# DLRM tower: embedding gathers, pairwise feature products, normalisations and a top MLP

A Trainium2 kernel in raw Bass, and a series of changes to it. Each change is traced through the code, then its result is given.

The kernel processes 512 samples in four groups of 128, each group holding 13 pairs of embedding tiles. Pool gathers rows into `emb`; PE transposes and projects each pair through three rotating `TU` tensors, combines the result into `PY` and forms Gram products in `PZ`, while the scalar and vector engines normalise between these stages. The vector engine's `stack` rearranges one half of `gram` into `zn`, `zr` and `zx`, and `merge` shuffles and selects before the flat layer. The flat layer and the three MLP layers share the single PSUM tensor `PF`. PE, the scalar engine and the vector engine each run their own unrolled loop of 78 steps, and semaphore counts order every handover between engines.

## The inputs

The reference program's inputs, by name, type and shape:

~~~text
r_dense_t: float32 [512, 256]
ids: int32 [512, 26]
tbl_0: float32 [1250, 64]
tbl_1: float32 [12500, 64]
tbl_2: float32 [12500, 64]
tbl_3: float32 [1250, 64]
tbl_4: float32 [12500, 64]
tbl_5: float32 [1250, 64]
tbl_6: float32 [1250, 64]
tbl_7: float32 [1000, 64]
tbl_8: float32 [1250, 64]
tbl_9: float32 [1250, 64]
tbl_10: float32 [1000, 64]
tbl_11: float32 [1250, 64]
tbl_12: float32 [1250, 64]
tbl_13: float32 [1000, 64]
tbl_14: float32 [1000, 64]
tbl_15: float32 [125000, 64]
tbl_16: float32 [125000, 64]
tbl_17: float32 [1000, 64]
tbl_18: float32 [12500, 64]
tbl_19: float32 [1250, 64]
tbl_20: float32 [1250, 64]
tbl_21: float32 [1000, 64]
tbl_22: float32 [125000, 64]
tbl_23: float32 [12500, 64]
tbl_24: float32 [12500, 64]
tbl_25: float32 [1000, 64]
W_top1: float32 [768, 512]
b_top1: float32 [512]
W_top2: float32 [512, 256]
b_top2: float32 [256]
W_top3: float32 [256, 1]
L0_rec_Wd: float32 [128, 256]
L0_rec_gd: float32 [128]
L0_rec_bd: float32 [128]
L0_rec_Ws: float32 [128, 64]
L0_rec_gs: float32 [128]
L0_rec_bs: float32 [128]
L0_rec_Wsi: float32 [32, 26]
L0_rec_gsi: float32 [32]
L0_rec_bsi: float32 [32]
L0_rec_Wl: float32 [512, 528]
L0_rec_gl: float32 [512]
L0_rec_bl: float32 [512]
~~~

## The kernel

This version passes the check below.

~~~python
from contextlib import ExitStack
import numpy as np
import concourse.bass as bass
from concourse import mybir
ALU = mybir.AluOpType
ACT = mybir.ActivationFunctionType
AX_X = mybir.AxisListType.X
F32 = mybir.dt.float32
BF16 = mybir.dt.bfloat16
I32 = mybir.dt.int32
P = 128
EPS = 1e-5
B = 512
NF = 26
D = 64
E = 128
PR = 32
DENSE = 256
OUT = 512
KEPT = 384
H1 = 512
H2 = 256
GROUP = 128
NG = B // GROUP
TILES = GROUP * NF // P
PAIRS = TILES // 2
HALF = TILES // 2
QS = 16
QUARTERS = GROUP // QS
ITEMS = PR + 2
SLOTS = QS // 2
NZ = GROUP // 2
KC = PR // 8
ROW_ONE, ROW_S, ROW_XS = 32, 64, 96
ROWS_X = ROW_XS + 1
def span(tile):
    k = tile % HALF
    return P * k // NF, (P * k + P - 1) // NF
SPANS = [span(k)[1] - span(k)[0] + 1 for k in range(HALF)]
AT = [sum(SPANS[:k]) for k in range(HALF)]
NSPAN = sum(SPANS)
def pieces(tile):
    lo, hi = span(tile)
    base = (tile // HALF) * (HALF * P // NF)
    out = []
    for q in range(QUARTERS):
        a, b = max(base + lo, QS * q), min(base + hi, QS * q + QS - 1)
        if a <= b:
            out.append((q, (a - QS * q) * PR, (b - a + 1) * PR, (AT[tile % HALF] + a - base - lo) * PR))
    return out
LAST_PAIR = [((QS * NF * (q + 1) - 1) // P) // 2 for q in range(QUARTERS)]
FIRST_TILE = [QS * NF * q // P for q in range(QUARTERS)]
STEPS = NG * PAIRS
T_AHEAD, U_AHEAD = 4, 2
NORM_LAG, GRAM_LAG, COPY_LAG = 1, 2, 3
def due(step, lag):
    g, j = divmod(step - lag, PAIRS)
    return [(g, q) for q in range(QUARTERS) if LAST_PAIR[q] == j and 0 <= g < NG]
def gram_entry(p, k):
    i, c = p % PR, 4 * k + p // PR
    return None if i == c else (i, c) if i > c else (PR - 1 - i, PR - 1 - c)
PARTS = [(h, r) for h in range(2) for r in range(4)]
NTU, NPY = 3, 3
def wait_if_any(eng, semaphore, value):
    if value > 0:
        eng.wait_ge(semaphore, value)
def dlrm_tower(nc, t):
    ctx = ExitStack()
    with ctx:
        def sb(name, shape, dt=F32):
            return ctx.enter_context(nc.sbuf_tensor(name, shape, dt))
        def pb(name, shape):
            return ctx.enter_context(nc.psum_tensor(name, shape, F32))
        def sem(name):
            return ctx.enter_context(nc.semaphore(name))
        index_parts = sb("index_parts", [P, NG * TILES + HALF], I32)
        ids, bases = index_parts[:, 0:NG * TILES], index_parts[:, NG * TILES:]
        rows_at = sb("rows_at", [P, NG * TILES // HALF, HALF], I32)
        emb = sb("emb", [P, NG * TILES, D])
        embT = sb("embT", [P, PAIRS, P])
        proj = sb("proj", [P, PAIRS, 2, E])
        junk = sb("junk", [P, 2, E])
        u_ms = sb("u_ms", [P, PAIRS, 2])
        u_sd = sb("u_sd", [P, PAIRS, 2])
        u_r = sb("u_r", [P, PAIRS, 2])
        ysq = sb("ysq", [P, 2, QS, PR])
        y_ms = sb("y_ms", [P, QUARTERS, QS])
        y_sd = sb("y_sd", [P, QUARTERS, QS])
        y_r = sb("y_r", [P, QUARTERS, QS])
        T = sb("T", [P, GROUP, ITEMS])
        gram = sb("gram", [2 * PR, 2, ITEMS, NZ])
        zn = sb("zn", [P, KC, 2, NZ])
        zr = sb("zr", [P, KC, 2, NZ])
        zx = sb("zx", [P, 2, NZ])
        f_bn = sb("f_bn", [P, 6])
        f_mv = sb("f_mv", [P, 2])
        f_sd = sb("f_sd", [P, 1])
        f_r = sb("f_r", [P, 1])
        znorm = sb("znorm", [P, KEPT])
        zT = sb("zT", [P, KEPT // P, GROUP])
        h1 = sb("h1", [P, H1 // P, GROUP])
        h2 = sb("h2", [P, H2 // P, GROUP])
        y_row = sb("y_row", [1, B])
        wbd = sb("wbd", [P, NSPAN, PR])
        proj_w = sb("proj_w", [P, P + 2 * E])
        ident = proj_w[:, 0:P]
        wsT = proj_w[:, P:].rearrange("p (t e) -> p t e", t=2)
        comb_w = sb("comb_w", [P, HALF * PR + NSPAN + E + 2])
        wsi_rows = comb_w[:, 0:HALF * PR].rearrange("p (k c) -> p k c", c=PR)
        in_span = comb_w[:, HALF * PR:HALF * PR + NSPAN]
        gs_b = comb_w[:, HALF * PR + NSPAN:HALF * PR + NSPAN + E]
        gdbd = comb_w[:, HALF * PR + NSPAN + E:]
        wsi_m = sb("wsi_m", [P, HALF])
        ws_m = sb("ws_m", [P, 2])
        bias9 = sb("bias9", [9, E + PR])
        sel9 = sb("sel9", [9, 3, E + PR])
        part = sb("part", [9, 3, E + PR], BF16)
        rest = sb("rest", [9, 2, E + PR])
        chosen = sb("chosen", [9, 3, E + PR])
        acc9 = sb("acc9", [9, E + PR])
        bias_l = sb("bias_l", [9, E], BF16)
        bias_r = sb("bias_r", [9, QS, PR], BF16)
        wdT = sb("wdT", [P, DENSE // P, E])
        wd_m = sb("wd_m", [P, DENSE // P])
        denseT = sb("denseT", [P, DENSE // P, B])
        xsq = sb("xsq", [P, NG, E])
        x_ms = sb("x_ms", [P, NG])
        x_sd = sb("x_sd", [P, NG])
        x_r = sb("x_r", [P, NG])
        x_rows = sb("x_rows", [P, NG, E])
        xT = sb("xT", [P, B])
        xs = sb("xs", [P, NG, 2, NZ])
        wl = sb("wl", [P, KC, OUT])
        wlx = sb("wlx", [PR, OUT])
        wl5 = sb("wl5", [P, OUT])
        gb = sb("gb", [P, 4, KC])
        gg = sb("gg", [P, 4, KC])
        sel = sb("sel", [P, 2, KC, PR])
        fold = sb("fold", [P, KC, ROWS_X])
        fold_b = sb("fold_b", [P, KC, PR])
        foldx = sb("foldx", [PR, ROWS_X])
        gbsi = sb("gbsi", [PR, 2])
        mask = sb("mask", [P, KC], I32)
        glbl = sb("glbl", [P, 2, KEPT // P])
        w1 = sb("w1", [P, (KEPT + DENSE) // P, H1])
        b1 = sb("b1", [P, H1 // P])
        w2 = sb("w2", [P, H1 // P, H2])
        b2 = sb("b2", [P, H2 // P])
        w3 = sb("w3", [P, H2 // P])
        ones = sb("ones", [P, 9])
        eps = sb("eps", [P, 1])
        warm = sb("warm", [P, 1])
        TU = [pb(f"tu{i}", [P, 512]) for i in range(NTU)]
        PY = [pb(f"py{i}", [P, QS, PR]) for i in range(NPY)]
        PZ = pb("pz", [P, 512])
        PZv = PZ[:, 0:SLOTS * ITEMS].rearrange("p (b c) -> p b c", c=ITEMS)
        PF = pb("pf", [P, 512])
        l_ids = sem("l_ids")
        l_proj = sem("l_proj")
        l_comb = sem("l_comb")
        l_nine = sem("l_nine")
        l_dense = sem("l_dense")
        l_late = sem("l_late")
        rows_ready = sem("rows_ready")
        gathered = [sem(f"gathered{pair}") for pair in range(STEPS)]
        consts_ready = sem("consts_ready")
        t_done = sem("t_done")
        u_done = sem("u_done")
        y_done = sem("y_done")
        z_done = sem("z_done")
        f_done = sem("f_done")
        tz_done = sem("tz_done")
        m1_done = sem("m1_done")
        m2_done = sem("m2_done")
        m3_done = sem("m3_done")
        x_done = sem("x_done")
        sc_done = sem("sc_done")
        sc_ready = sem("sc_ready")
        xs_done = sem("xs_done")
        xt_done = sem("xt_done")
        w5_done = sem("w5_done")
        embT_ready = sem("embT_ready")
        u_ms_ready = sem("u_ms_ready")
        u_sd_ready = sem("u_sd_ready")
        ysq_ready = sem("ysq_ready")
        y_sd_ready = sem("y_sd_ready")
        xcol_ready = sem("xcol_ready")
        gram_ready = sem("gram_ready")
        f_sd_ready = sem("f_sd_ready")
        zT_ready = sem("zT_ready")
        h1_ready = sem("h1_ready")
        h2_ready = sem("h2_ready")
        y_ready = sem("y_ready")
        x_ms_ready = sem("x_ms_ready")
        xT_ready = sem("xT_ready")
        x_sd_ready = sem("x_sd_ready")
        xs_ready = sem("xs_ready")
        zx_xs_ready = sem("zx_xs_ready")
        wl5_ready = sem("wl5_ready")
        dve_setup = sem("dve_setup")
        wsT_ready = sem("wsT_ready")
        wbd_ready = sem("wbd_ready")
        wsi_ready = sem("wsi_ready")
        wd_ready = sem("wd_ready")
        bias_ready = sem("bias_ready")
        x_r_ready = sem("x_r_ready")
        x_rows_ready = sem("x_rows_ready")
        wl_ready = sem("wl_ready")
        fold_ready = sem("fold_ready")
        u_r_ready = sem("u_r_ready")
        proj_ready = sem("proj_ready")
        y_ms_ready = sem("y_ms_ready")
        y_r_ready = sem("y_r_ready")
        T_ready = sem("T_ready")
        f_bn_ready = sem("f_bn_ready")
        f_mv_ready = sem("f_mv_ready")
        f_r_ready = sem("f_r_ready")
        znorm_ready = sem("znorm_ready")
        stacked = sem("stacked")
        turned = sem("turned")
        merged = sem("merged")
        stored = sem("stored")
        block = ctx.enter_context(nc.Block())
        @block.sync
        def _(sp):
            sp.dma_start(index_parts[:, :], t["index_parts"]).then_inc(l_ids, 16)
            sp.dma_start(proj_w[:, :], t["proj_w"]).then_inc(l_proj, 16)
            sp.dma_start(bias9[:, 0:E], t["bs"].partition_broadcast(9)).then_inc(l_nine, 16)
            sp.dma_start(sel9[:, :, :], t["sel9"]).then_inc(l_nine, 16)
            sp.wait_ge(gathered[0], 32)
            for dst, src in ((wl, "wl"), (wlx, "wlx"), (gb, "gb"), (sel, "sel"), (gbsi, "gbsi"), (mask, "mask"),
                             (glbl, "glbl"), (w1, "w1"), (b1, "b1"), (w2, "w2"), (b2, "b2"), (w3, "w3")):
                sp.dma_start(dst[tuple(slice(None) for _ in dst.shape)], t[src]).then_inc(l_late, 16)
            sp.wait_ge(y_ready, NG)
            sp.dma_start(t["out"].rearrange("b one -> one b"), y_row[:, :]).then_inc(stored, 16)
            sp.wait_ge(stored, 16)
        @block.gpsimd
        def _(pool):
            pool.memset(eps[:, :], EPS).then_inc(consts_ready, 1)
            pool.memset(ones[:, :], 1.0).then_inc(consts_ready, 1)
            pool.wait_ge(l_ids, 16)
            def gather(tiles):
                for k in tiles:
                    pool.indirect_dma_start(
                        emb[:, k, :], None, t["tables"],
                        bass.IndirectOffsetOnAxis(ap=rows_at[:, k // HALF, k % HALF:k % HALF + 1], axis=0),
                    ).then_inc(gathered[k // 2], 16)
            pool.tensor_tensor(rows_at[:, :, :], ids.rearrange("p (h k) -> p h k", k=HALF),
                               bases.unsqueeze(1).to_broadcast([P, NG * TILES // HALF, HALF]),
                               ALU.add).then_inc(rows_ready, 1)
            pool.wait_ge(rows_ready, 1)
            gather(range(HALF))
            pool.memset(T[:, :, PR + 1:PR + 2], 1.0).then_inc(consts_ready, 1)
            pool.memset(fold[:, :, :], 0.0).then_inc(consts_ready, 1)
            pool.memset(foldx[:, :], 0.0).then_inc(consts_ready, 1)
            pool.memset(zx[:, :, :], 0.0).then_inc(consts_ready, 1)
            pool.wait_ge(consts_ready, 6)
            pool.memset(zx[ROW_ONE:ROW_ONE + 1, :, :], 1.0).then_inc(consts_ready, 1)
            pool.wait_ge(consts_ready, 7)
            gather(range(HALF, NG * TILES))
        @block.tensor
        def _(pe):
            def transposes(g, j):
                pe.wait_ge(gathered[g * PAIRS + j], 32)
                wait_if_any(pe, proj_ready, g * PAIRS + j + 1 - NTU)
                pe.transpose(TU[(PAIRS * g + j) % NTU][:, 0:P], emb[:, g * TILES + 2 * j:g * TILES + 2 * j + 2, :].rearrange("p t d -> p (t d)"),
                             ident).then_inc(t_done, 1)
            def project(g, j):
                pe.wait_ge(embT_ready, g * PAIRS + j + 1)
                pe.matmul(TU[(PAIRS * g + j) % NTU][:, P:P + 2 * E], embT[:, j, :], proj_w[:, P:],
                          start=True, stop=True).then_inc(u_done, 1)
            def combine(g, j):
                pe.wait_ge(proj_ready, g * PAIRS + j + 1)
                for tile in (2 * j, 2 * j + 1):
                    if g == 0 and tile < HALF:
                        pe.wait_ge(wbd_ready, tile + 1)
                    for q, col, n, at in pieces(tile):
                        if tile == FIRST_TILE[q]:
                            wait_if_any(pe, T_ready, g * QUARTERS + q + 1 - NPY)
                            pe.matmul(PY[(QUARTERS * g + q) % NPY][:, :, :].rearrange("p b c -> p (b c)"), bias_l[:, :],
                                      bias_r[:, :, :].rearrange("p b c -> p (b c)"),
                                      start=True, stop=False, skip_group_check=True)
                        mm = pe.matmul(PY[(QUARTERS * g + q) % NPY][:, :, :].rearrange("p b c -> p (b c)")[:, col:col + n],
                                       proj[:, j, tile % 2, :],
                                       wbd[:, :, :].rearrange("p b c -> p (b c)")[:, at:at + n],
                                       start=False, stop=col + n == QS * PR, skip_group_check=True)
                mm.then_inc(y_done, 1)
            def gram_products(g, q):
                pe.wait_ge(T_ready, g * QUARTERS + q + 1)
                if q == 0:
                    pe.wait_ge(xcol_ready, g + 1)
                wait_if_any(pe, gram_ready, g * QUARTERS + q)
                for s in range(QS):
                    h, b = s % 2, s // 2
                    of = T[:, QS * q + s, 0:ITEMS]
                    mm = pe.matmul(PZ[PR * h:PR * h + PR, ITEMS * b:ITEMS * (b + 1)], of[:, 0:PR], of,
                                   start=True, stop=True)
                mm.then_inc(z_done, 1)
            def flat_layer(g, chunks):
                for k in chunks:
                    if k == 0:
                        pe.wait_ge(merged, g + 1)
                        pe.wait_ge(zx_xs_ready, g + 1)
                        wait_if_any(pe, y_ready, g)
                        if g == 0:
                            pe.wait_ge(wl5_ready, 1)
                            pe.wait_ge(wl_ready, KC)
                    if k < KC:
                        mm = pe.matmul(PF[:, :], zn[:, k, :, :].rearrange("p h b -> p (h b)"), wl[:, k, :],
                                       start=(k == 0), stop=False)
                    else:
                        pe.matmul(PF[:, :], zx[0:ROWS_X, :, :].rearrange("p h b -> p (h b)"), wl5[0:ROWS_X, :],
                                  start=False, stop=True).then_inc(f_done, 1)
            def z_transposes(g):
                pe.wait_ge(znorm_ready, g + 1)
                for c in range(KEPT // P):
                    mm = pe.transpose(PF[:, P * c:P * c + P], znorm[:, P * c:P * c + P], ident)
                mm.then_inc(tz_done, 1)
            def mlp1(g, columns):
                pe.wait_ge(zT_ready, g + 1)
                for m in columns:
                    for n, c in enumerate((3, 4, 0, 1, 2)):
                        rhs = zT[:, c, :] if c < 3 else denseT[:, c - 3, bass.ds(g * GROUP, GROUP)]
                        mm = pe.matmul(PF[:, P * m:P * m + P], w1[:, c, P * m:P * m + P], rhs,
                                       start=(n == 0), stop=(n == 4))
                mm.then_inc(m1_done, 1)
            def mlp2(g):
                pe.wait_ge(h1_ready, g + 1)
                for m in range(H2 // P):
                    for c in range(H1 // P):
                        mm = pe.matmul(PF[:, P * m:P * m + P], w2[:, c, P * m:P * m + P], h1[:, c, :],
                                       start=(c == 0), stop=(c == H1 // P - 1))
                mm.then_inc(m2_done, 1)
            def mlp3(g):
                pe.wait_ge(h2_ready, g + 1)
                for c in range(H2 // P):
                    mm = pe.matmul(PF[0:1, 0:GROUP], w3[:, c:c + 1], h2[:, c, :],
                                   start=(c == 0), stop=(c == H2 // P - 1))
                mm.then_inc(m3_done, 1)
            def last_layers(g, since):
                if since == 8:
                    flat_layer(g, (0, 1))
                if since == 9:
                    flat_layer(g, (2, 3))
                if since == 10:
                    flat_layer(g, (4,))
                if since == 12:
                    z_transposes(g)
                if since == 14:
                    mlp1(g, (0, 1))
                if since == 15:
                    mlp1(g, (2, 3))
                if since == 17:
                    mlp2(g)
                if since == 19:
                    mlp3(g)
            def bias_sums():
                pe.wait_ge(wsi_ready, 1)
                pe.matmul(PZ[0:9, 0:PR], ones[0:NF, :], wsi_rows[0:NF, 0, :], start=True, stop=True).then_inc(sc_done, 1)
            def x_projected():
                pe.wait_ge(wd_ready, 1)
                pe.wait_ge(l_dense, 32)
                for g in range(NG):
                    for c in range(DENSE // P):
                        mm = pe.matmul(PF[:, E * g:E * g + E], denseT[:, c, GROUP * g:GROUP * (g + 1)], wdT[:, c, :],
                                       start=(c == 0), stop=(c == DENSE // P - 1))
                mm.then_inc(x_done, 1)
            def x_transposes():
                pe.wait_ge(x_rows_ready, 1)
                for g in range(NG):
                    mm = pe.transpose(PF[:, GROUP * g:GROUP * (g + 1)], x_rows[:, g, :], ident)
                mm.then_inc(xt_done, 1)
            def x_sums():
                pe.wait_ge(xT_ready, 1)
                pe.matmul(PF[0:1, :], ones[:, 0:1], xT[:, :], start=True, stop=True).then_inc(xs_done, 1)
            def folded_weights():
                pe.wait_ge(fold_ready, 1)
                pe.wait_ge(xs_ready, 1)
                for k in range(KC):
                    pe.matmul(PF[0:ROWS_X, :], fold[:, k, :], wl[:, k, :], start=(k == 0), stop=False)
                pe.matmul(PF[0:ROWS_X, :], foldx[:, :], wlx[:, :], start=False, stop=True).then_inc(w5_done, 1)
            pe.wait_ge(consts_ready, 2)
            pe.wait_ge(l_proj, 16)
            bias_sums()
            transposes(0, 0)
            pe.wait_ge(wsT_ready, 1)
            project(0, 0)
            x_projected()
            transposes(0, 1)
            project(0, 1)
            pe.wait_ge(bias_ready, 1)
            for pair in range(2, T_AHEAD):
                transposes(0, pair)
            for step in range(STEPS + 2 * PAIRS):
                g, j = divmod(step, PAIRS)
                if step < STEPS:
                    combine(g, j)
                if step + U_AHEAD < STEPS:
                    project(*divmod(step + U_AHEAD, PAIRS))
                if step + T_AHEAD < STEPS:
                    transposes(*divmod(step + T_AHEAD, PAIRS))
                if step == 0:
                    x_transposes()
                if step == 3:
                    x_sums()
                if step == 8:
                    folded_weights()
                for group, quarter in due(step, GRAM_LAG):
                    gram_products(group, quarter)
                for group in range(NG):
                    last_layers(group, step - PAIRS * (group + 1))
        @block.scalar
        def _(act):
            act.dma_start(comb_w[:, :], t["comb_w"]).then_inc(l_comb, 16)
            act.dma_start(wdT[:, :, :], t["wdT"]).then_inc(l_dense, 16)
            act.dma_start(denseT[:, :, :], t["denseT"]).then_inc(l_dense, 16)
            def embT_copy(g, j):
                act.wait_ge(t_done, g * PAIRS + j + 1)
                act.activation(embT[:, j, :], TU[(PAIRS * g + j) % NTU][:, 0:P], ACT.Copy).then_inc(embT_ready, 1)
            def u_spread(g, j):
                act.wait_ge(u_done, g * PAIRS + j + 1)
                for i in range(2):
                    a = act.activation(junk[:, i, :], TU[(PAIRS * g + j) % NTU][:, P + E * i:P + E * (i + 1)], ACT.Square,
                                       scale=float(E) ** -0.5, accum_out=u_ms[:, j, i:i + 1])
                a.then_inc(u_ms_ready, 1)
                act.wait_ge(u_ms_ready, g * PAIRS + j + 1)
                act.activation(u_sd[:, j, :], u_ms[:, j, :], ACT.Sqrt, bias=eps[:, :]).then_inc(u_sd_ready, 1)
            def y_square(g, q):
                act.wait_ge(y_done, g * PAIRS + LAST_PAIR[q] + 1)
                act.activation(ysq[:, q % 2, :, :], PY[(QUARTERS * g + q) % NPY][:, :, :], ACT.Square,
                               scale=float(PR) ** -0.5).then_inc(ysq_ready, 1)
            def y_spread(g, q):
                act.wait_ge(y_ms_ready, g * QUARTERS + q + 1)
                act.activation(y_sd[:, q, :], y_ms[:, q, :], ACT.Sqrt, bias=eps[:, :]).then_inc(y_sd_ready, 1)
            def gram_copy(g, q):
                act.wait_ge(z_done, g * QUARTERS + q + 1)
                wait_if_any(act, stacked, g - 1)
                act.activation(gram[:, g % 2, :, SLOTS * q:SLOTS * (q + 1)], PZv[0:2 * PR].rearrange("p b c -> p c b"),
                               ACT.Copy).then_inc(gram_ready, 1)
            def x_columns(g):
                wait_if_any(act, z_done, g * QUARTERS)
                act.activation(T[:, :, PR], xT[:, bass.ds(g * GROUP, GROUP)], ACT.Copy).then_inc(xcol_ready, 1)
            def last_layers(g, since):
                if since == 3:
                    wait_if_any(act, f_done, g)
                    act.activation(zx[ROW_XS:ROW_XS + 1, :, :].rearrange("p h b -> p (h b)"),
                                   xs[ROW_XS:ROW_XS + 1, g, :, :].rearrange("p h b -> p (h b)"),
                                   ACT.Copy).then_inc(zx_xs_ready, 1)
                if since == 11:
                    act.wait_ge(f_mv_ready, g + 1)
                    act.activation(f_sd[:, :], f_mv[:, 1:2], ACT.Sqrt, bias=eps[:, :]).then_inc(f_sd_ready, 1)
                if since == 12:
                    act.wait_ge(tz_done, g + 1)
                    for c in range(KEPT // P):
                        a = act.activation(zT[:, c, :].rearrange("p (b h) -> p h b", h=2),
                                           PF[:, P * c:P * c + P].rearrange("p (h b) -> p h b", h=2),
                                           ACT.Identity, scale=glbl[:, 0, c:c + 1], bias=glbl[:, 1, c:c + 1])
                    a.then_inc(zT_ready, 1)
                if since == 15:
                    act.wait_ge(m1_done, 2 * g + 2)
                    for m in range(H1 // P):
                        a = act.activation(h1[:, m, :], PF[:, P * m:P * m + P], ACT.Relu, bias=b1[:, m:m + 1])
                    a.then_inc(h1_ready, 1)
                if since == 18:
                    act.wait_ge(m2_done, g + 1)
                    for m in range(H2 // P):
                        a = act.activation(h2[:, m, :], PF[:, P * m:P * m + P], ACT.Relu, bias=b2[:, m:m + 1])
                    a.then_inc(h2_ready, 1)
                if since == 20:
                    act.wait_ge(m3_done, g + 1)
                    act.activation(y_row[0:1, bass.ds(g * GROUP, GROUP)], PF[0:1, 0:GROUP],
                                   ACT.Copy).then_inc(y_ready, 1)
            def x_spread():
                act.wait_ge(x_done, 1)
                for g in range(NG):
                    a = act.activation(xsq[:, g, :], PF[:, E * g:E * g + E], ACT.Square, scale=float(E) ** -0.5,
                                       accum_out=x_ms[:, g:g + 1])
                a.then_inc(x_ms_ready, 1)
                act.wait_ge(x_ms_ready, 1)
                act.activation(x_sd[:, :], x_ms[:, :], ACT.Sqrt, bias=eps[:, :]).then_inc(x_sd_ready, 1)
            def x_scaled():
                act.wait_ge(xt_done, 1)
                act.activation(xT[:, :], PF[:, :], ACT.Identity, scale=gdbd[:, 0:1],
                               bias=gdbd[:, 1:2]).then_inc(xT_ready, 1)
            act.wait_ge(consts_ready, 2)
            act.activation(warm[:, :], eps[:, :], ACT.Sqrt)
            act.wait_ge(l_comb, 16)
            embT_copy(0, 0)
            u_spread(0, 0)
            embT_copy(0, 1)
            x_spread()
            u_spread(0, 1)
            for pair in range(2, T_AHEAD):
                embT_copy(0, pair)
            for step in range(STEPS + 2 * PAIRS):
                g, j = divmod(step, PAIRS)
                if step == PAIRS:
                    act.wait_ge(l_late, 16 * 12)
                    act.wait_ge(consts_ready, 7)
                for group, quarter in due(step, COPY_LAG):
                    gram_copy(group, quarter)
                for group, quarter in due(step, 0):
                    y_square(group, quarter)
                if step + U_AHEAD < STEPS:
                    u_spread(*divmod(step + U_AHEAD, PAIRS))
                if step + T_AHEAD < STEPS:
                    embT_copy(*divmod(step + T_AHEAD, PAIRS))
                for group, quarter in due(step, 0):
                    y_spread(group, quarter)
                if step == 1:
                    x_scaled()
                if j == 2 and step < STEPS:
                    x_columns(g)
                if step == 4:
                    act.wait_ge(xs_done, 1)
                    act.activation(xs[ROW_XS:ROW_XS + 1, :, :, :].rearrange("p g h b -> p g b h"),
                                   PF[0:1, :].rearrange("p (g b h) -> p g b h", g=NG, h=2),
                                   ACT.Copy).then_inc(xs_ready, 1)
                if step == 10:
                    act.wait_ge(w5_done, 1)
                    act.activation(wl5[0:ROWS_X, :], PF[0:ROWS_X, :], ACT.Copy).then_inc(wl5_ready, 1)
                for group in range(NG):
                    last_layers(group, step - PAIRS * (group + 1))
        @block.vector
        def _(dve):
            steps = [0]
            def chain(ins):
                steps[0] += 1
                ins.then_inc(dve_setup, 1)
                dve.wait_ge(dve_setup, steps[0])
            def centre(w, m, n):
                chain(dve.tensor_reduce(m, w, AX_X, ALU.add))
                chain(dve.tensor_scalar(m, m, -1.0 / n, None, ALU.mult))
                bc = m.unsqueeze(2).to_broadcast([*w.shape]) if len(w.shape) == 3 else m.to_broadcast([*w.shape])
                return dve.tensor_tensor(w, w, bc, ALU.add)
            def bias_parts():
                dve.wait_ge(l_nine, 32)
                dve.wait_ge(sc_done, 1)
                chain(dve.tensor_copy(bias9[:, E:], PZ[0:9, 0:PR]))
                chain(dve.tensor_copy(part[:, 0, :], bias9[:, :]))
                chain(dve.tensor_tensor(rest[:, 0, :], bias9[:, :], part[:, 0, :], ALU.subtract))
                chain(dve.tensor_copy(part[:, 1, :], rest[:, 0, :]))
                chain(dve.tensor_tensor(rest[:, 1, :], rest[:, 0, :], part[:, 1, :], ALU.subtract))
                chain(dve.tensor_copy(part[:, 2, :], rest[:, 1, :]))
                chain(dve.tensor_tensor(chosen[:, :, :], part[:, :, :], sel9[:, :, :], ALU.mult))
                chain(dve.tensor_reduce(acc9[:, :], chosen[:, :, :].rearrange("p i w -> p w i"), AX_X, ALU.add))
                chain(dve.tensor_copy(bias_l[:, :], acc9[:, 0:E]))
                dve.tensor_copy(bias_r[:, :, :], acc9[:, E:].unsqueeze(1).to_broadcast([9, QS, PR])).then_inc(bias_ready, 1)
            def place(k):
                n = SPANS[k]
                dve.tensor_tensor(wbd[:, AT[k]:AT[k] + n, :], wsi_rows[:, k, :].unsqueeze(1).to_broadcast([P, n, PR]),
                                  in_span[:, AT[k]:AT[k] + n].unsqueeze(2).to_broadcast([P, n, PR]),
                                  ALU.mult).then_inc(wbd_ready, 1)
            def x_normalised():
                dve.wait_ge(x_sd_ready, 1)
                dve.reciprocal(x_r[:, :], x_sd[:, :]).then_inc(x_r_ready, 1)
                dve.wait_ge(x_r_ready, 1)
                dve.tensor_tensor(x_rows[:, :, :], PF[:, :].rearrange("p (g e) -> p g e", e=E),
                                  x_r[:, :].unsqueeze(2).to_broadcast([P, NG, E]), ALU.mult).then_inc(x_rows_ready, 1)
            def fold_weights():
                dve.wait_ge(l_late, 16 * 12)
                dve.wait_ge(consts_ready, 7)
                ga, gB, ba, bB = (gb[:, i, :] for i in range(4))
                chain(dve.tensor_tensor(gg[:, 0, :], ga, gB, ALU.mult))
                chain(dve.tensor_tensor(gg[:, 1, :], ga, bB, ALU.mult))
                chain(dve.tensor_tensor(gg[:, 2, :], gB, ba, ALU.mult))
                chain(dve.tensor_tensor(gg[:, 3, :], ba, bB, ALU.mult))
                chain(dve.tensor_tensor(fold_b[:, :, :], sel[:, 1, :, :],
                                        gg[:, 2, :].unsqueeze(2).to_broadcast([P, KC, PR]), ALU.mult))
                to = fold[:, :, ROW_S:ROW_S + PR]
                chain(dve.tensor_tensor(to, sel[:, 0, :, :], gg[:, 1, :].unsqueeze(2).to_broadcast([P, KC, PR]), ALU.mult))
                chain(dve.tensor_tensor(to, to, fold_b[:, :, :], ALU.add))
                chain(dve.tensor_scalar(fold[:, :, ROW_ONE:ROW_ONE + 1], gg[:, 3, :].unsqueeze(2), float(E), None,
                                        ALU.mult))
                chain(dve.tensor_scalar(foldx[:, 0:PR], ident[0:PR, 0:PR], gbsi[:, 0:1], None, ALU.mult))
                dve.tensor_copy(foldx[:, ROW_XS:ROW_XS + 1], gbsi[:, 1:2]).then_inc(fold_ready, 1)
            def scale_wl(k):
                dve.wait_ge(w5_done, 1)
                dve.tensor_scalar(wl[:, k, :], wl[:, k, :], gg[:, 0, k:k + 1], None, ALU.mult).then_inc(wl_ready, 1)
            def project(g, j):
                dve.wait_ge(u_sd_ready, g * PAIRS + j + 1)
                dve.reciprocal(u_r[:, j, :], u_sd[:, j, :]).then_inc(u_r_ready, 1)
                dve.wait_ge(u_r_ready, g * PAIRS + j + 1)
                for i in range(2):
                    a = dve.scalar_tensor_tensor(out=proj[:, j, i, :], in0=TU[(PAIRS * g + j) % NTU][:, P + E * i:P + E * (i + 1)],
                                                 scalar=u_r[:, j, i:i + 1], in1=gs_b,
                                                 op0=ALU.mult, op1=ALU.mult)
                a.then_inc(proj_ready, 1)
            def y_sums(g, q):
                dve.wait_ge(ysq_ready, g * QUARTERS + q + 1)
                dve.tensor_reduce(y_ms[:, q, :], ysq[:, q % 2, :, :], AX_X, ALU.add).then_inc(y_ms_ready, 1)
            def normalise(g, q):
                dve.wait_ge(y_sd_ready, g * QUARTERS + q + 1)
                dve.reciprocal(y_r[:, q, :], y_sd[:, q, :]).then_inc(y_r_ready, 1)
                dve.wait_ge(y_r_ready, g * QUARTERS + q + 1)
                dve.tensor_tensor(T[:, QS * q:QS * (q + 1), 0:PR], PY[(QUARTERS * g + q) % NPY][:, :, :],
                                  y_r[:, q, :].unsqueeze(2).to_broadcast([P, QS, PR]), ALU.mult).then_inc(T_ready, 1)
            def stack(g, samples, parts, signal):
                dve.wait_ge(gram_ready, g * QUARTERS + (samples.stop + SLOTS - 1) // SLOTS)
                wait_if_any(dve, f_done, g)
                for h, r in parts:
                    of = gram[PR * h:PR * h + PR, g % 2, :, samples]
                    dve.tensor_copy(zn[PR * r:PR * r + PR, :, h, samples], of[:, r:PR // 2:4, :])
                    a = dve.tensor_copy(zr[PR * r:PR * r + PR, :, h, samples], of[:, PR - 1 - r:PR // 2 - 1:-4, :])
                    if r == 3:
                        dve.tensor_copy(zx[0:PR, h, samples], of[:, PR, :])
                        a = dve.tensor_copy(zx[ROW_S:ROW_S + PR, h, samples], of[:, PR + 1, :])
                if signal:
                    a.then_inc(stacked, 1)
            def merge(g):
                dve.wait_ge(stacked, g + 1)
                flat = zr[:, :, :, :].rearrange("p k h b -> p (k h b)")
                dve.stream_shuffle(flat, flat, [PR - 1 - i for i in range(PR)]).then_inc(turned, 1)
                dve.wait_ge(turned, g + 1)
                dve.copy_predicated(zn[:, :, :, :].rearrange("p k h b -> p k (h b)"),
                                    mask[:, :].unsqueeze(2).to_broadcast([P, KC, GROUP]),
                                    zr[:, :, :, :].rearrange("p k h b -> p k (h b)")).then_inc(merged, 1)
            def last_layers(g, since):
                if g < NG - 1 and 3 <= since < 7:
                    stack(g, slice(0, NZ), PARTS[2 * (since - 3):2 * (since - 2)], since == 6)
                if g == NG - 1:
                    if since in (0, 1):
                        stack(g, slice(0, NZ - 2 * SLOTS), PARTS[4 * since:4 * since + 4], False)
                    if since == 3:
                        stack(g, slice(NZ - 2 * SLOTS, NZ), PARTS, True)
                if since == 7:
                    merge(g)
                if since == 11:
                    dve.wait_ge(f_done, g + 1)
                    dve.bn_stats(f_bn[:, :], PF[:, :]).then_inc(f_bn_ready, 1)
                    dve.wait_ge(f_bn_ready, g + 1)
                    dve.bn_aggr(f_mv[:, :], f_bn[:, :]).then_inc(f_mv_ready, 1)
                if since == 12:
                    dve.wait_ge(f_sd_ready, g + 1)
                    dve.reciprocal(f_r[:, :], f_sd[:, :]).then_inc(f_r_ready, 1)
                    dve.wait_ge(f_r_ready, g + 1)
                    dve.tensor_scalar(znorm[:, :], PF[:, 0:KEPT], f_mv[:, 0:1], f_r[:, :],
                                      ALU.subtract, ALU.mult).then_inc(znorm_ready, 1)
            dve.wait_ge(l_proj, 16)
            centre(wsT, ws_m[:, :], E).then_inc(wsT_ready, 1)
            dve.wait_ge(l_comb, 16)
            chain(centre(wsi_rows, wsi_m[:, :], PR))
            dve.sem_inc(wsi_ready, 1)
            place(0)
            place(1)
            dve.wait_ge(l_dense, 32)
            centre(wdT[:, :, :], wd_m[:, :], E).then_inc(wd_ready, 1)
            project(0, 0)
            bias_parts()
            place(2)
            place(3)
            project(0, 1)
            x_normalised()
            for step in range(STEPS + 2 * PAIRS):
                g, j = divmod(step, PAIRS)
                for tile in (2 * step + 4, 2 * step + 5):
                    if tile < HALF:
                        place(tile)
                for group, quarter in due(step, NORM_LAG):
                    normalise(group, quarter)
                for group in range(NG):
                    if step - PAIRS * (group + 1) == 12:
                        last_layers(group, 12)
                for group, quarter in due(step, 0):
                    y_sums(group, quarter)
                if step + U_AHEAD < STEPS:
                    project(*divmod(step + U_AHEAD, PAIRS))
                if step == 6:
                    fold_weights()
                if 10 <= step < 10 + KC:
                    scale_wl(step - 10)
                for group in range(NG):
                    if step - PAIRS * (group + 1) != 12:
                        last_layers(group, step - PAIRS * (group + 1))
def layouts(inputs):
    f32 = np.float32
    a = {k: np.asarray(v) for k, v in inputs.items()}
    tables = [a[f"tbl_{f}"] for f in range(NF)]
    base = np.cumsum([0] + [x.shape[0] for x in tables[:-1]]).astype(np.int32)
    row = np.arange(HALF * P)
    out = {"tables": np.concatenate(tables, axis=0)}
    ids = a["ids"].reshape(NG * TILES, P).T
    out["index_parts"] = np.concatenate([ids, base[row % NF].reshape(HALF, P).T], axis=1)
    wsT = np.zeros((2, D, 2, E), f32)
    wsT[0, :, 0] = wsT[1, :, 1] = a["L0_rec_Ws"].T
    out["proj_w"] = np.concatenate([np.eye(P, dtype=f32), wsT.reshape(P, 2 * E)], axis=1)
    in_span = np.zeros((P, NSPAN), f32)
    for k in range(HALF):
        for p in range(P):
            in_span[p, AT[k] + (P * k + p) // NF - span(k)[0]] = 1
    wsi_rows = a["L0_rec_Wsi"].T[(row % NF).reshape(HALF, P).T]
    out["comb_w"] = np.concatenate([wsi_rows.reshape(P, HALF * PR), in_span, np.tile(a["L0_rec_gs"], (P, 1)),
                                    a["L0_rec_gd"][:, None], a["L0_rec_bd"][:, None]], axis=1)
    out["bs"] = a["L0_rec_bs"]
    nine = np.arange(9)[:, None]
    sel9 = np.zeros((9, 3, E + PR), f32)
    sel9[:, :, :E] = (nine // 3 == np.arange(3))[:, :, None]
    sel9[:, :, E:] = (nine % 3 == np.arange(3))[:, :, None]
    out["sel9"] = sel9
    out["wdT"] = np.ascontiguousarray(a["L0_rec_Wd"].T.reshape(DENSE // P, P, E).transpose(1, 0, 2))
    out["denseT"] = np.ascontiguousarray(a["r_dense_t"].T.reshape(DENSE // P, P, B).transpose(1, 0, 2))
    wl_in, gsi, bsi = a["L0_rec_Wl"], a["L0_rec_gsi"], a["L0_rec_bsi"]
    wl = np.zeros((P, KC, OUT), f32)
    gb = np.zeros((P, 4, KC), f32)
    sel = np.zeros((P, 2, KC, PR), f32)
    mask = np.zeros((P, KC), np.int32)
    for p in range(P):
        for k in range(KC):
            if gram_entry(p, k):
                i, c = gram_entry(p, k)
                wl[p, k, :] = wl_in[:, (i + 1) * i // 2 + c + 1]
                gb[p, :, k] = gsi[c], gsi[i], bsi[c], bsi[i]
                sel[p, 0, k, c] = sel[p, 1, k, i] = 1
                mask[p, k] = p % PR < 4 * k + p // PR
    out |= {"wl": wl, "gb": gb, "sel": sel, "mask": mask}
    out["wlx"] = np.stack([wl_in[:, (i + 1) * i // 2] for i in range(PR)], axis=0)
    out["gbsi"] = np.stack([gsi, bsi], axis=1)
    glbl = np.stack([a["L0_rec_gl"][:KEPT], a["L0_rec_bl"][:KEPT]])
    out["glbl"] = np.ascontiguousarray(glbl.reshape(2, KEPT // P, P).transpose(2, 0, 1))
    w1 = np.concatenate([a["W_top1"][:KEPT], a["W_top1"][OUT:]], axis=0)
    out["w1"] = np.ascontiguousarray(w1.reshape(-1, P, H1).transpose(1, 0, 2))
    out["b1"] = np.ascontiguousarray(a["b_top1"].reshape(-1, P).T)
    out["w2"] = np.ascontiguousarray(a["W_top2"].reshape(-1, P, H2).transpose(1, 0, 2))
    out["b2"] = np.ascontiguousarray(a["b_top2"].reshape(-1, P).T)
    out["w3"] = np.ascontiguousarray(a["W_top3"].reshape(-1, P).T)
    return out
def kernel(**inputs):
    import concourse.bacc as bacc
    from concourse.bass_utils import run_bass_kernel_spmd
    nc = bacc.Bacc("TRN2", target_bir_lowering=False, num_devices=1)
    arrays = {f"{k}_dram": v for k, v in layouts(inputs).items()}
    t = {k[:-5]: nc.dram_tensor(k, v.shape, mybir.dt.from_np(v.dtype), kind="ExternalInput").ap()
         for k, v in arrays.items()}
    t["out"] = nc.dram_tensor("y_dram", (B, 1), F32, kind="ExternalOutput").ap()
    dlrm_tower(nc, t)
    r = run_bass_kernel_spmd(nc, [arrays], core_ids=[0])
    return r.results[0]["y_dram"]
~~~

## The check

Each version is built for the chip and then run in the instruction-level simulator with its race detector on. The run must end, and the outputs must be finite and agree with the reference within bounds. A version can fail by a data race (a PSUM bank conflict among them), a semaphore race, a deadlock, NaN or inf, wrong values, a read of memory that it has not written, or a refusal by the build. The simulator fills memory that was never written with NaN and refuses most reads of bytes that still belong to an earlier tile.

## Change 1, to the kernel above

~~~diff
--- before.py
+++ after.py
@@ -162,7 +162,7 @@
         l_dense = sem("l_dense")
         l_late = sem("l_late")
         rows_ready = sem("rows_ready")
-        gathered = [sem(f"gathered{pair}") for pair in range(STEPS)]
+        gathered = [sem(f"gathered{j}") for j in range(PAIRS)]
         consts_ready = sem("consts_ready")
         t_done = sem("t_done")
         u_done = sem("u_done")
@@ -244,7 +244,7 @@
                     pool.indirect_dma_start(
                         emb[:, k, :], None, t["tables"],
                         bass.IndirectOffsetOnAxis(ap=rows_at[:, k // HALF, k % HALF:k % HALF + 1], axis=0),
-                    ).then_inc(gathered[k // 2], 16)
+                    ).then_inc(gathered[k // 2 % PAIRS], 16)
             pool.tensor_tensor(rows_at[:, :, :], ids.rearrange("p (h k) -> p h k", k=HALF),
                                bases.unsqueeze(1).to_broadcast([P, NG * TILES // HALF, HALF]),
                                ALU.add).then_inc(rows_ready, 1)
@@ -261,7 +261,7 @@
         @block.tensor
         def _(pe):
             def transposes(g, j):
-                pe.wait_ge(gathered[g * PAIRS + j], 32)
+                pe.wait_ge(gathered[j], g * 32 + 32)
                 wait_if_any(pe, proj_ready, g * PAIRS + j + 1 - NTU)
                 pe.transpose(TU[(PAIRS * g + j) % NTU][:, 0:P], emb[:, g * TILES + 2 * j:g * TILES + 2 * j + 2, :].rearrange("p t d -> p (t d)"),
                              ident).then_inc(t_done, 1)
@@ -325,7 +325,7 @@
                                        start=(n == 0), stop=(n == 4))
                 mm.then_inc(m1_done, 1)
             def mlp2(g):
-                pe.wait_ge(h1_ready, g + 1)
+                pe.wait_ge(h1_ready, 2 * g + 2)
                 for m in range(H2 // P):
                     for c in range(H1 // P):
                         mm = pe.matmul(PF[:, P * m:P * m + P], w2[:, c, P * m:P * m + P], h1[:, c, :],
@@ -456,9 +456,9 @@
                                            PF[:, P * c:P * c + P].rearrange("p (h b) -> p h b", h=2),
                                            ACT.Identity, scale=glbl[:, 0, c:c + 1], bias=glbl[:, 1, c:c + 1])
                     a.then_inc(zT_ready, 1)
-                if since == 15:
-                    act.wait_ge(m1_done, 2 * g + 2)
-                    for m in range(H1 // P):
+                if since in (15, 16):
+                    act.wait_ge(m1_done, 2 * g + since - 14)
+                    for m in range(2 * (since - 15), 2 * (since - 14)):
                         a = act.activation(h1[:, m, :], PF[:, P * m:P * m + P], ACT.Relu, bias=b1[:, m:m + 1])
                     a.then_inc(h1_ready, 1)
                 if since == 18:
~~~

The change keeps one `gathered` semaphore per pair position, shared by all groups with cumulative waits, and splits the scalar engine's `h1` Relu into two halves, with `mlp2` waiting for both. Two things are to be checked: whether `gathered[j]` at `g * 32 + 32` proves that both gathers of that group's pair have landed, and whether the first half's read of `PF` is ordered against the remaining `mlp1` writes.

`gather` issues tiles 0 to 103 from Pool, each adding 16 to `gathered[k // 2 % PAIRS]`. `gathered[0]` takes tiles 0 and 1, then 26 and 27 of group 1. Pool's waits are on `l_ids`, `rows_ready` and `consts_ready`, so tile 26 can be in flight beside tiles 0 and 1. The Trainium skill, "DMA: Bandwidth & Descriptors", says the 16 arrives as single increments from engines finishing independently, so a count of 32 may include tile 26's. Nothing orders that increment after `sp.wait_ge(gathered[0], 32)`: a semaphore race. At SP it only starts loads early; PE's own wait for 32 has the same gap and could transpose unlanded rows.

`mlp1` adds 1 to `m1_done` for columns 0 and 1, and 1 for columns 2 and 3. At `since` 15 the Relu waits only for the former, so it may read `PF`, one bank, during the latter's writes: a second fault. It is met later: PE needs `gathered[0]` at 64 in step 9, and reaches group 0's columns 2 and 3 in step 28.

Verdict: it fails with a semaphore race.

Result: the version failed with a semaphore race.

~~~text
SemaphoreRace: Pool (I-166) increments semaphore 107:gathered0 from 32 to 48 and is not ordered after SP (I-57)'s wait for it >= 32, which can be met by Pool (I-81) (incremented it to 16), Pool (I-84) (incremented it to 32) and also by Pool (I-84) (incremented it to 32) and this update: on hardware the wait may pass after either.
~~~

## Change 2, to the kernel above

~~~diff
--- before.py
+++ after.py
@@ -456,9 +456,9 @@
                                            PF[:, P * c:P * c + P].rearrange("p (h b) -> p h b", h=2),
                                            ACT.Identity, scale=glbl[:, 0, c:c + 1], bias=glbl[:, 1, c:c + 1])
                     a.then_inc(zT_ready, 1)
-                if since == 15:
-                    act.wait_ge(m1_done, 2 * g + 2)
-                    for m in range(H1 // P):
+                if since in (15, 16):
+                    act.wait_ge(m1_done, 2 * g + since - 14)
+                    for m in range(2 * (since - 15), 2 * (since - 14)):
                         a = act.activation(h1[:, m, :], PF[:, P * m:P * m + P], ACT.Relu, bias=b1[:, m:m + 1])
                     a.then_inc(h1_ready, 1)
                 if since == 18:
~~~

The change splits the scalar engine's `h1` Relu into two halves, each waiting for its own `m1_done` count and each incrementing `h1_ready`. Two things are to be checked: whether the first half's read of `PF` is ordered against the `mlp1` matmuls of columns 2 and 3, and whether the `h1_ready` count awaited in `mlp2` implies that all four column blocks of `h1` for that group are written.

`PF` is `[P, 512]` in float32, 2048 bytes per partition, one PSUM bank. PE writes group 0's columns 0 and 1 at step 27 and columns 2 and 3 at step 28, each `mlp1` call adding 1 to `m1_done`. The first Relu, also at step 28, waits for `2 * g + since - 14`, which is 1, so it follows the first call alone. The scalar engine's other waits in that step reach no further than a transpose that PE issues before `last_layers`. The read of block 0 can therefore coincide with the matmuls into blocks 2 and 3, a data race. The Trainium skill, "PSUM — Partial Sum Buffer", makes a matmul write beside a ScalarE read of one bank and quadrant a collision, even on disjoint columns.

`h1_ready` rises by 2 per group, but `mlp2` waits for `g + 1`. Group 0's first half alone meets that, so blocks 2 and 3 of `h1` may be unwritten. This second fault is met later: `mlp2` runs at step 30, after the colliding matmuls.

Verdict: it fails with a data race.

Result: the version failed with a data race.

~~~text
PsumBankConflict: PSUM bank conflict (core 0): Activation READ(pf) and the earlier PE WRITE(pf) both use PSUM bank 7, partitions 0-31, and nothing orders them: the earlier instruction is PE instruction #456 and engine Activation is only synchronized with PE instructions through #446. Two engines may not access one 2048-byte PSUM bank within the same 32-partition quadrant at the same time, reads included and whether or not their bytes overlap (here partitions 0-127 on PE and 0-127 on Activation): the bank is one single-ported RAM per partition and the hardware does not arbitrate. On trn2 the NEFF runs to completion and NRT reports TRAINIUM_NC_ERROR_TYPE_PSUM_COLLISION (NRT_EXEC_COMPLETED_WITH_ERR, code 1004), a colliding read can return corrupted data and a colliding Activation or DVE write is mostly dropped; measured for every pairing of a PE write, an Activation read or write and a DVE read or write in one block, clean across quadrants and across banks. Order the two with a semaphore wait, or put them on different banks. (neuron-cc's scheduler fences such pairs, in a pass concourse does not run; Tile serializes the accesses to each PSUM bank.)
[cut]
~~~

## Change 3, to the kernel above

~~~diff
--- before.py
+++ after.py
@@ -51,7 +51,7 @@
 LAST_PAIR = [((QS * NF * (q + 1) - 1) // P) // 2 for q in range(QUARTERS)]
 FIRST_TILE = [QS * NF * q // P for q in range(QUARTERS)]
 STEPS = NG * PAIRS
-T_AHEAD, U_AHEAD = 4, 2
+T_AHEAD, U_AHEAD = 3, 2
 NORM_LAG, GRAM_LAG, COPY_LAG = 1, 2, 3
 def due(step, lag):
     g, j = divmod(step - lag, PAIRS)
@@ -59,7 +59,7 @@
 def gram_entry(p, k):
     i, c = p % PR, 4 * k + p // PR
     return None if i == c else (i, c) if i > c else (PR - 1 - i, PR - 1 - c)
-PARTS = [(h, r) for h in range(2) for r in range(4)]
+STACKING = 16 * 2 * (2 * 4 + 2)
 NTU, NPY = 3, 3
 def wait_if_any(eng, semaphore, value):
     if value > 0:
@@ -162,7 +162,7 @@
         l_dense = sem("l_dense")
         l_late = sem("l_late")
         rows_ready = sem("rows_ready")
-        gathered = [sem(f"gathered{pair}") for pair in range(STEPS)]
+        gathered = [sem(f"gathered{j}") for j in range(PAIRS)]
         consts_ready = sem("consts_ready")
         t_done = sem("t_done")
         u_done = sem("u_done")
@@ -231,6 +231,20 @@
             for dst, src in ((wl, "wl"), (wlx, "wlx"), (gb, "gb"), (sel, "sel"), (gbsi, "gbsi"), (mask, "mask"),
                              (glbl, "glbl"), (w1, "w1"), (b1, "b1"), (w2, "w2"), (b2, "b2"), (w3, "w3")):
                 sp.dma_start(dst[tuple(slice(None) for _ in dst.shape)], t[src]).then_inc(l_late, 16)
+            def stack(g, samples):
+                sp.wait_ge(gram_ready, g * QUARTERS + samples.stop // SLOTS)
+                wait_if_any(sp, f_done, g)
+                for h in range(2):
+                    of = gram[PR * h:PR * h + PR, g % 2, :, samples]
+                    for r in range(4):
+                        sp.dma_start(zn[PR * r:PR * r + PR, :, h, samples], of[:, r:PR // 2:4, :]).then_inc(stacked, 16)
+                        sp.dma_start(zr[PR * r:PR * r + PR, :, h, samples],
+                                     of[:, PR - 1 - r:PR // 2 - 1:-4, :]).then_inc(stacked, 16)
+                    sp.dma_start(zx[0:PR, h, samples], of[:, PR, :]).then_inc(stacked, 16)
+                    sp.dma_start(zx[ROW_S:ROW_S + PR, h, samples], of[:, PR + 1, :]).then_inc(stacked, 16)
+            sp.wait_ge(consts_ready, 7)
+            for g in range(NG):
+                stack(g, slice(0, NZ))
             sp.wait_ge(y_ready, NG)
             sp.dma_start(t["out"].rearrange("b one -> one b"), y_row[:, :]).then_inc(stored, 16)
             sp.wait_ge(stored, 16)
@@ -244,7 +258,7 @@
                     pool.indirect_dma_start(
                         emb[:, k, :], None, t["tables"],
                         bass.IndirectOffsetOnAxis(ap=rows_at[:, k // HALF, k % HALF:k % HALF + 1], axis=0),
-                    ).then_inc(gathered[k // 2], 16)
+                    ).then_inc(gathered[k // 2 % PAIRS], 16)
             pool.tensor_tensor(rows_at[:, :, :], ids.rearrange("p (h k) -> p h k", k=HALF),
                                bases.unsqueeze(1).to_broadcast([P, NG * TILES // HALF, HALF]),
                                ALU.add).then_inc(rows_ready, 1)
@@ -261,7 +275,7 @@
         @block.tensor
         def _(pe):
             def transposes(g, j):
-                pe.wait_ge(gathered[g * PAIRS + j], 32)
+                pe.wait_ge(gathered[j], g * 32 + 32)
                 wait_if_any(pe, proj_ready, g * PAIRS + j + 1 - NTU)
                 pe.transpose(TU[(PAIRS * g + j) % NTU][:, 0:P], emb[:, g * TILES + 2 * j:g * TILES + 2 * j + 2, :].rearrange("p t d -> p (t d)"),
                              ident).then_inc(t_done, 1)
@@ -325,7 +339,7 @@
                                        start=(n == 0), stop=(n == 4))
                 mm.then_inc(m1_done, 1)
             def mlp2(g):
-                pe.wait_ge(h1_ready, g + 1)
+                pe.wait_ge(h1_ready, 2 * g + 2)
                 for m in range(H2 // P):
                     for c in range(H1 // P):
                         mm = pe.matmul(PF[:, P * m:P * m + P], w2[:, c, P * m:P * m + P], h1[:, c, :],
@@ -434,7 +448,7 @@
                 act.activation(y_sd[:, q, :], y_ms[:, q, :], ACT.Sqrt, bias=eps[:, :]).then_inc(y_sd_ready, 1)
             def gram_copy(g, q):
                 act.wait_ge(z_done, g * QUARTERS + q + 1)
-                wait_if_any(act, stacked, g - 1)
+                wait_if_any(act, stacked, STACKING * (g - 1))
                 act.activation(gram[:, g % 2, :, SLOTS * q:SLOTS * (q + 1)], PZv[0:2 * PR].rearrange("p b c -> p c b"),
                                ACT.Copy).then_inc(gram_ready, 1)
             def x_columns(g):
@@ -595,20 +609,8 @@
                 dve.wait_ge(y_r_ready, g * QUARTERS + q + 1)
                 dve.tensor_tensor(T[:, QS * q:QS * (q + 1), 0:PR], PY[(QUARTERS * g + q) % NPY][:, :, :],
                                   y_r[:, q, :].unsqueeze(2).to_broadcast([P, QS, PR]), ALU.mult).then_inc(T_ready, 1)
-            def stack(g, samples, parts, signal):
-                dve.wait_ge(gram_ready, g * QUARTERS + (samples.stop + SLOTS - 1) // SLOTS)
-                wait_if_any(dve, f_done, g)
-                for h, r in parts:
-                    of = gram[PR * h:PR * h + PR, g % 2, :, samples]
-                    dve.tensor_copy(zn[PR * r:PR * r + PR, :, h, samples], of[:, r:PR // 2:4, :])
-                    a = dve.tensor_copy(zr[PR * r:PR * r + PR, :, h, samples], of[:, PR - 1 - r:PR // 2 - 1:-4, :])
-                    if r == 3:
-                        dve.tensor_copy(zx[0:PR, h, samples], of[:, PR, :])
-                        a = dve.tensor_copy(zx[ROW_S:ROW_S + PR, h, samples], of[:, PR + 1, :])
-                if signal:
-                    a.then_inc(stacked, 1)
             def merge(g):
-                dve.wait_ge(stacked, g + 1)
+                dve.wait_ge(stacked, STACKING * (g + 1))
                 flat = zr[:, :, :, :].rearrange("p k h b -> p (k h b)")
                 dve.stream_shuffle(flat, flat, [PR - 1 - i for i in range(PR)]).then_inc(turned, 1)
                 dve.wait_ge(turned, g + 1)
@@ -616,13 +618,6 @@
                                     mask[:, :].unsqueeze(2).to_broadcast([P, KC, GROUP]),
                                     zr[:, :, :, :].rearrange("p k h b -> p k (h b)")).then_inc(merged, 1)
             def last_layers(g, since):
-                if g < NG - 1 and 3 <= since < 7:
-                    stack(g, slice(0, NZ), PARTS[2 * (since - 3):2 * (since - 2)], since == 6)
-                if g == NG - 1:
-                    if since in (0, 1):
-                        stack(g, slice(0, NZ - 2 * SLOTS), PARTS[4 * since:4 * since + 4], False)
-                    if since == 3:
-                        stack(g, slice(NZ - 2 * SLOTS, NZ), PARTS, True)
                 if since == 7:
                     merge(g)
                 if since == 11:
~~~

The change moves the `gram` stacking to sync-engine DMAs, shares `gathered` semaphores across groups, lowers `T_AHEAD` to 3 and makes `mlp2` wait for `h1_ready` at `2 * g + 2`. Two things are to be checked: whether `gathered[j]` at `g * 32 + 32` proves that both gathers of that group's pair have landed, and whether the `h1_ready` increments reach the count that `mlp2` awaits in each group.

`gathered[0]` takes 16 from each of tiles 0 and 1 and, through `k // 2 % PAIRS`, from tiles 26 and 27 of group 1. Pool's waits are on `l_ids`, `rows_ready` and `consts_ready`, so tile 26 can be in flight while tiles 0 and 1 are incomplete. Its increments come singly from 16 engines and can stand in for missing ones. Nothing orders them after `sp.wait_ge(gathered[0], 32)`, which can be met with or without them: a semaphore race. At SP a chip would only load early, but PE's own wait for 32 has the same gap before it reads `emb`.

The scalar engine adds 1 to `h1_ready` per group, while group 0's `mlp2` awaits 2. The second increment needs `m1_done` at 4, from group 1's `mlp1`, which PE issues after the stalled `mlp2`. That circle is a second fault, a deadlock. The race is met first: PE needs `gathered[0]` at 64 in step 10 and reaches `mlp2` in step 30.

Verdict: it fails with a semaphore race.

Result: the version failed with a semaphore race.

~~~text
SemaphoreRace: Pool (I-254) increments semaphore 107:gathered0 from 32 to 48 and is not ordered after SP (I-57)'s wait for it >= 32, which can be met by Pool (I-169) (incremented it to 16), Pool (I-172) (incremented it to 32) and also by Pool (I-172) (incremented it to 32) and this update: on hardware the wait may pass after either.
~~~

## Change 4, to the kernel above

~~~diff
--- before.py
+++ after.py
@@ -59,7 +59,7 @@
 def gram_entry(p, k):
     i, c = p % PR, 4 * k + p // PR
     return None if i == c else (i, c) if i > c else (PR - 1 - i, PR - 1 - c)
-PARTS = [(h, r) for h in range(2) for r in range(4)]
+STACKING = 16 * 2 * (2 * 4 + 2)
 NTU, NPY = 3, 3
 def wait_if_any(eng, semaphore, value):
     if value > 0:
@@ -231,6 +231,20 @@
             for dst, src in ((wl, "wl"), (wlx, "wlx"), (gb, "gb"), (sel, "sel"), (gbsi, "gbsi"), (mask, "mask"),
                              (glbl, "glbl"), (w1, "w1"), (b1, "b1"), (w2, "w2"), (b2, "b2"), (w3, "w3")):
                 sp.dma_start(dst[tuple(slice(None) for _ in dst.shape)], t[src]).then_inc(l_late, 16)
+            def stack(g, samples):
+                sp.wait_ge(gram_ready, g * QUARTERS + samples.stop // SLOTS)
+                wait_if_any(sp, f_done, g)
+                for h in range(2):
+                    of = gram[PR * h:PR * h + PR, g % 2, :, samples]
+                    for r in range(4):
+                        sp.dma_start(zn[PR * r:PR * r + PR, :, h, samples], of[:, r:PR // 2:4, :]).then_inc(stacked, 16)
+                        sp.dma_start(zr[PR * r:PR * r + PR, :, h, samples],
+                                     of[:, PR - 1 - r:PR // 2 - 1:-4, :]).then_inc(stacked, 16)
+                    sp.dma_start(zx[0:PR, h, samples], of[:, PR, :]).then_inc(stacked, 16)
+                    sp.dma_start(zx[ROW_S:ROW_S + PR, h, samples], of[:, PR + 1, :]).then_inc(stacked, 16)
+            sp.wait_ge(consts_ready, 7)
+            for g in range(NG):
+                stack(g, slice(0, NZ))
             sp.wait_ge(y_ready, NG)
             sp.dma_start(t["out"].rearrange("b one -> one b"), y_row[:, :]).then_inc(stored, 16)
             sp.wait_ge(stored, 16)
@@ -434,7 +448,7 @@
                 act.activation(y_sd[:, q, :], y_ms[:, q, :], ACT.Sqrt, bias=eps[:, :]).then_inc(y_sd_ready, 1)
             def gram_copy(g, q):
                 act.wait_ge(z_done, g * QUARTERS + q + 1)
-                wait_if_any(act, stacked, g - 1)
+                wait_if_any(act, stacked, STACKING * (g - 1))
                 act.activation(gram[:, g % 2, :, SLOTS * q:SLOTS * (q + 1)], PZv[0:2 * PR].rearrange("p b c -> p c b"),
                                ACT.Copy).then_inc(gram_ready, 1)
             def x_columns(g):
@@ -595,20 +609,8 @@
                 dve.wait_ge(y_r_ready, g * QUARTERS + q + 1)
                 dve.tensor_tensor(T[:, QS * q:QS * (q + 1), 0:PR], PY[(QUARTERS * g + q) % NPY][:, :, :],
                                   y_r[:, q, :].unsqueeze(2).to_broadcast([P, QS, PR]), ALU.mult).then_inc(T_ready, 1)
-            def stack(g, samples, parts, signal):
-                dve.wait_ge(gram_ready, g * QUARTERS + (samples.stop + SLOTS - 1) // SLOTS)
-                wait_if_any(dve, f_done, g)
-                for h, r in parts:
-                    of = gram[PR * h:PR * h + PR, g % 2, :, samples]
-                    dve.tensor_copy(zn[PR * r:PR * r + PR, :, h, samples], of[:, r:PR // 2:4, :])
-                    a = dve.tensor_copy(zr[PR * r:PR * r + PR, :, h, samples], of[:, PR - 1 - r:PR // 2 - 1:-4, :])
-                    if r == 3:
-                        dve.tensor_copy(zx[0:PR, h, samples], of[:, PR, :])
-                        a = dve.tensor_copy(zx[ROW_S:ROW_S + PR, h, samples], of[:, PR + 1, :])
-                if signal:
-                    a.then_inc(stacked, 1)
             def merge(g):
-                dve.wait_ge(stacked, g + 1)
+                dve.wait_ge(stacked, STACKING * (g + 1))
                 flat = zr[:, :, :, :].rearrange("p k h b -> p (k h b)")
                 dve.stream_shuffle(flat, flat, [PR - 1 - i for i in range(PR)]).then_inc(turned, 1)
                 dve.wait_ge(turned, g + 1)
@@ -616,13 +618,6 @@
                                     mask[:, :].unsqueeze(2).to_broadcast([P, KC, GROUP]),
                                     zr[:, :, :, :].rearrange("p k h b -> p k (h b)")).then_inc(merged, 1)
             def last_layers(g, since):
-                if g < NG - 1 and 3 <= since < 7:
-                    stack(g, slice(0, NZ), PARTS[2 * (since - 3):2 * (since - 2)], since == 6)
-                if g == NG - 1:
-                    if since in (0, 1):
-                        stack(g, slice(0, NZ - 2 * SLOTS), PARTS[4 * since:4 * since + 4], False)
-                    if since == 3:
-                        stack(g, slice(NZ - 2 * SLOTS, NZ), PARTS, True)
                 if since == 7:
                     merge(g)
                 if since == 11:
~~~

The change moves the stacking of `gram` into `zn`, `zr` and `zx` from the vector engine to sync-engine DMAs, and counts `stacked` in units of `STACKING`. Two things are to be checked: whether the `stacked` counts awaited in `merge` and `gram_copy` imply that every DMA of the intended group has landed, and whether the waits in `stack` order its writes after the previous group's last readers.

Per group, `stack` issues 2 × (4 × 2 + 2) = 20 DMAs of 16, so `stacked` rises by 320, which is `STACKING`. Group `g + 1`'s DMAs wait for `f_done` at `g + 1`; `flat_layer` signals that after awaiting `merged` at `g + 1`, which `merge` signals after its own wait on `stacked`. No later DMA can fill the count, so `STACKING * (g + 1)` means every DMA through group `g` has landed. In `gram_copy`, group 2 awaits 320: group 0's reads of half 0 are finished before it is overwritten.

SP waits for `gram_ready` at `8 * (g + 1)`, one per quarter copied, and for `f_done` at `g`. The `zx` matmul signals `f_done` behind four `zn` matmuls, and the Trainium skill, "TensorE: Matmul & The Clock Gate", has matmuls complete in program order. The last reader of `zr` signals `merged`, which precedes them. The DMAs into `zx` touch rows 0 to 31 and 64 to 95, after the memsets through `consts_ready` at 7. Every write follows the last readers.

Verdict: it passes the check.

Result: the version passed the check.
